# A change to a kernel

A Trainium2 kernel in raw Bass. Each change is traced through the code before it is run; then its result is given, and at the end why.

## The inputs

From the reference program:

~~~python
kernel_name = 'mk_flamingo_gated_d1_seqx_r8_f0e491'
~~~

The reference program's inputs, by name, type and shape:

~~~text
x: float32 [4, 256, 256]
ctx_512: float32 [4, 256, 64]
g_xattn: float32 [1]
g_ffn: float32 [1]
L0_xattn_q_norm_w: float32 [256]
L0_xattn_k_norm_w: float32 [64]
L0_xattn_w_out: float32 [256, 256]
L0_ffn_wq: float32 [256, 2048]
L0_ffn_bq: float32 [2048]
L0_ffn_wk: float32 [256, 2048]
L0_ffn_bk: float32 [2048]
L0_ffn_wv: float32 [256, 2048]
L0_ffn_bv: float32 [2048]
L0_ffn_wo: float32 [2048, 256]
L0_ffn_bo: float32 [256]
L0_ffn_ln1_w: float32 [256]
L0_ffn_ln1_b: float32 [256]
L0_ffn_ln2_w: float32 [256]
L0_ffn_ln2_b: float32 [256]
L0_ffn_w_gate: float32 [256, 4]
L0_ffn_we1: float32 [4, 256, 256]
L0_ffn_be1: float32 [4, 256]
L0_ffn_we2: float32 [4, 256, 256]
L0_ffn_be2: float32 [4, 256]
~~~

## The kernel

This version passes the check below. Parts that the changes do not touch are left out, as marked.

~~~python
from contextlib import ExitStack
import numpy as np
import concourse.bass as bass
from concourse import mybir
F32 = mybir.dt.float32
F32R = mybir.dt.float32r
BF16 = mybir.dt.bfloat16
I32 = mybir.dt.int32
ALU = mybir.AluOpType
ACT = mybir.ActivationFunctionType
AX = mybir.AxisListType
P = 128
B, S, D = 4, 256, 256
NT = B * S // P
KT = D // P
XH, XG, XD = 16, 4, 16
XS = 8
XP = 12
VP = 32
TLAG, VLAG = 3, 5
H, HD = 16, 128
NP = H // 2
U = 2 * B
NU = NP * U
LEAD = 6
E, I, IT = 4, 256, 2
NE = E * IT
WE_CUT = (KT * E * I + NE * D) // NP
BIG = 1e30
EPS = 1e-5
RSQRT_SEED = 1597463007.0
C_ID, C_MASK, C_XCOS, C_XSIN, C_RCOSQ, C_RSINQ, C_RCOSK, C_RSINK, C_TIE = 0, 128, 384, 416, 448, 704, 960, 1216, 1472
C_END = 1488
B_BQ, B_BK, B_L1W, B_L1B, B_L2W, B_L2B, B_BE1, B_END = 0, 16, 32, 34, 36, 38, 40, 48
R_QW, R_KW, R_BO, R_GX, R_GF, R_END = 0, 256, 320, 576, 577, 578
W_Q, W_K, W_V = 0, 1, 2
def build_kernel(nc, x, ctx_in, cst, cols, rows, bv, wqkv, wo, w_out_t, w_gate, be2, we, out):
    with ExitStack() as stack:
        def sb(name, shape, dt=F32):
            return stack.enter_context(nc.sbuf_tensor(name, shape, dt))
        def ps(name, shape=(P, 512), dt=F32):
            return stack.enter_context(nc.psum_tensor(name, list(shape), dt))
        def sem(name):
            return stack.enter_context(nc.semaphore(name))
# ... lines 45 to 50 left out
        bv_sb = sb("bv_sb", [P, H * HD])
# ... lines 52 to 74 left out
        QT = room[:, 0:4 * NT * P].rearrange("p (c n) -> p c n", c=4)
# ... lines 76 to 78 left out
        V = sb("V", [P, NT, 256])
# ... lines 80 to 83 left out
        PR = probs[:, 0:2, :]
# ... lines 85 to 95 left out
        G = sb("G", [P, 2, 512])
        GH = o_parts[:, :, :].rearrange("p m (k n) -> p m k n", k=IT)
        GL = qk_parts[:, :, :].rearrange("p m (k n) -> p m k n", k=IT)
# ... lines 99 to 101 left out
        kpack = V[:, :, :].rearrange("p t n -> p (t n)").bitcast(BF16).rearrange("p (n s d) -> p n s d", s=XS, d=XD)
        qpack = bv_sb[:, :].bitcast(BF16).rearrange("p (x t h s d) -> p x t h s d", x=2, t=2, h=8, s=XS)
        kT = yacc[:, :, :].rearrange("p t n -> p (t n)").bitcast(BF16).rearrange("p (b g n) -> p b g n", b=B, g=XG)
        qT = qk_room[:, :, :].rearrange("p a n -> p (a n)").bitcast(BF16).rearrange("p (x t h n) -> p x t h n", x=2, t=2, h=8)
        v_slots = room[:, 0:NT * XG * VP].rearrange("p (n d) -> p n d", d=VP)
        oT = V[:, 0:2, :]
        WC = sb("WC", [P, 2, 2, P])
        WS = sb("WS", [P, 2, 2, P])
        qf, qf2, qr = G[:, 0, 0:256], G[:, 0, 256:512], G[:, 1, 0:256]
        on = sb("on", [P, 2, D])
# ... lines 112 to 114 left out
        WKC = sb("WKC", [P, 2, 64])
        WKS = sb("WKS", [P, 2, 64])
# ... lines 117 to 121 left out
        bank = [ps(f"bank{n}") for n in range(8)]
        S_B = bank[0:2]
        PT_B = bank[2:4]
        O_B = bank[4:6]
        ident = cst_sb[:, C_ID:C_ID + P]
        ident_bf = bf_sb[:, 0:P]
        mask_bf = bf_sb[:, P:2 * P]
        names = """d_x0 d_x1 d_x2 d_x3 d_ctx d_cst d_rope d_cols d_rows d_bv d_wout d_small d_wqkv d_wo d_we d_sw0 d_sw1 d_out
        bf_ready dve_seq pool_seq ssk_done wtab_ready va_ready qn_ready q_parts qpack_ready kpack_ready
        m6_pe m7_pe m6_free m7_free s_pe s_max st_pe s_exp pv_pe oT_ready o_pe o_done tanh_done
        nh_ready yacc_init hT_ready hH_ready h_ready we_half we_ready
        wqk_ready wqk_half wqk_bias wv_ready wv_half wo_ready wo_half b_recip c_gmax c_gexp c_gdiff chunk_pe chunk_f chunk_cos chunk_sw rope_done split_high split_low
        b_s b_max b_exp b_norm b_pt b_ptcopy b_pv b_oH b_oL b_wo b_yadd v_pe v_ready
        c_nh c_tr c_hT c_hH c_h c_logit c_comb c_combT_pe c_combT c_be c_init c_mid c_gelu c_gH c_gL c_exp_pe c_acc c_fin"""
        s = {n: sem(n) for n in names.split()}
        def wait(eng, name, value):
            eng.wait_ge(s[name], value)
        x_v = x.rearrange("b (t p) d -> p (b t) d", p=P)
        ctx_v = ctx_in.rearrange("b (t p) d -> p (b t) d", p=P)
        out_v = out.rearrange("b (t p) d -> p (b t) d", p=P)
        def piece(k):
            g, j = divmod(k, 3)
            return (g, 0, [4 * g + n for n in range(4)]) if j == 0 else (g, 1, [4 * g + 2 * (j - 1) + n for n in range(2)])
        def block_of(z):
            return ((0, 0), (0, 1), (1, 1))[z]
        M6, M7 = [("Q", 0, 0, 0), ("Q", 0, 0, 1)], [("K", b) for b in range(B)]
        for b in range(B):
            M6 += [("Q", b, 1, 0), ("Q", b, 1, 1)] + ([("OT", b - 1)] if b else [])
            M6 += [("Q", b + 1, 0, 0), ("Q", b + 1, 0, 1)] if b + 1 < B else []
            M7 += [("PJ", b), ("NT", b)]
        M6 += [("OT", B - 1)]
        m6 = {e: n for n, e in enumerate(M6)}
        m7 = {e: n for n, e in enumerate(M7)}
        NPX = XP * B
        def steps(eng, step, peeled=1):
            for j in range(U):
                step(0, j)
            with eng.Fori(1, NP - peeled) as i:
                for j in range(U):
                    step(i, j)
            for i in range(NP - peeled, NP):
                for j in range(U):
                    step(i, j)
            for j in range(4):
                step(NP, j)
        def unit(i, j, lag):
            if not isinstance(i, int):
                return True
            return 0 <= U * i + j - lag < NU
        def chunk_at(j):
            return (j + LEAD) % 4, (j + LEAD) // 4 % 2
        def v_event(i, j):
            return j % 2 == 1 and (not isinstance(i, int) or (i < NP and 2 < B * i + (j + 3) // 2 < B * NP))
        def to_split(c, g):
            v = QT[:, c, 512 * g:512 * (g + 1)]
            if c % 2:
                return (v, *(k_split[:, m, c // 2, 512 * g:512 * (g + 1)] for m in range(2)))
            return (v.rearrange("p (b t n) -> p b t n", b=2, t=2)[:, :, 1, :], *(q_split[:, m, c // 2, 2 * g:2 * g + 2, :] for m in range(2)))
        def roped_low(eng, n, c, g):
            eng.wait_ge(s["split_high"], n + 1)
            v, high, low = to_split(c, g)
            eng.tensor_tensor(low, v, high.bitcast(F32), ALU.subtract).then_inc(s["split_low"], 1)
        h2T = qk_room[:, :, :].rearrange("p a n -> p (a n)").rearrange("p (k n) -> p k n", k=KT)
        second_nh = (nh, on)
        def output_bank(m):
            return bank[5 if isinstance(m, int) and m == NU // 2 - 1 else 7]
        def out_bank(m, hf):
            return bank[(6, 2)[m % 2] + hf]
        bank_bf = [bank[n][:, :].bitcast(BF16) for n in (6, 7)]
        block = stack.enter_context(nc.Block())
        @block.sync
        def _(sp):
            for b in range(B):
                sp.dma_start(x_sb[:, 2 * b:2 * b + 2, :], x_v[:, 2 * b:2 * b + 2, :]).then_inc(s[f"d_x{b}"], 16)
                if b == 0:
                    sp.dma_start(cst_sb[:, 0:C_RCOSQ], cst[:, 0:C_RCOSQ]).then_inc(s["d_cst"], 16)
            sp.dma_start(cols_sb[:, :], cols).then_inc(s["d_cols"], 16)
            sp.dma_start(cst_sb[:, C_RCOSQ:C_END], cst[:, C_RCOSQ:C_END]).then_inc(s["d_rope"], 16)
            sp.dma_start(stg[:, :, :, :], wqkv[0]).then_inc(s["d_wqkv"], 16)
            sp.dma_start(stgo[:, :, :], wo[0]).then_inc(s["d_wo"], 16)
            sp.dma_start(w_out_sb[:, :, :], w_out_t).then_inc(s["d_wout"], 16)
            sp.dma_start(stge[:, :], we[0]).then_inc(s["d_we"], 16)
            sp.dma_start(w_gate_sb[:, :, :], w_gate).then_inc(s["d_small"], 16)
            sp.dma_start(be2_sb[:, :], be2).then_inc(s["d_small"], 16)
            sp.wait_ge(s["wv_ready"], 1)
            sp.wait_ge(s["wqk_ready"], 4)
            sp.dma_start(stg[:, :, :, :], wqkv[1]).then_inc(s["d_wqkv"], 16)
            sp.wait_ge(s["wo_ready"], 1)
            sp.dma_start(stgo[:, :, :], wo[1]).then_inc(s["d_wo"], 16)
            sp.wait_ge(s["m6_pe"], m6["Q", B - 1, 1, 1] + 1)
            sp.dma_start(bv_sb[:, :], bv.to_broadcast([P, H * HD])).then_inc(s["d_bv"], 16)
            def swap(n, q):
                sp.wait_ge(s["chunk_f"], n + 1)
                sp.dma_start(qk_sw[0:64, q, :], qk_f[64:128, q, :]).then_inc(s[f"d_sw{q}"], 16)
                sp.dma_start(qk_sw[64:128, q, :], qk_f[0:64, q, :]).then_inc(s[f"d_sw{q}"], 16)
            for n in range(LEAD):
                swap(n, n % 2)
            def step(i, j):
                if unit(i, j, -LEAD):
                    swap(U * i + j + LEAD, j % 2)
            steps(sp, step)
            for b in range(B):
                sp.wait_ge(s["c_fin"], b + 1)
                sp.dma_start(out_v[:, 2 * b:2 * b + 2, :], yacc[:, 2 * b:2 * b + 2, :]).then_inc(s["d_out"], 16)
            sp.wait_ge(s["d_out"], 16 * B)
        @block.gpsimd
        def _(pool):
            seq = [0]
            def link(ins):
                seq[0] += 1
                ins.then_inc(s["pool_seq"], 1)
                pool.wait_ge(s["pool_seq"], seq[0])
            link(pool.memset(room[:, 0:NT * XG * VP], 0.0))
            pool.memset(v_slots[:, :, XD:XD + 1], 1.0).then_inc(s["va_ready"], 1)
            pool.wait_ge(s["d_rows"], 16)
            pool.wait_ge(s["d_cst"], 16)
            for t in range(2):
                def table(col, heads):
                    return cst_sb[:, col + t * XD:col + (t + 1) * XD].unsqueeze(1).to_broadcast([P, heads, XD])
# ... lines 241 to 254 left out
                    last = pool.tensor_tensor(ws[:, :, 8:16], w[:, :, 0:8], sn[:, :, 8:16], ALU.mult)
            link(last)
            def prep(b, X):
                if X == 0:
                    pool.wait_ge(s["qn_ready"], b + 1)
                if b:
                    pool.wait_ge(s["m6_pe"], m6["Q", b - 1, X, 1] + 1)
                qv = qn[:, :, X * P:(X + 1) * P]
                q4 = qv.rearrange("p t (h d) -> p t h d", d=XD)
                g4 = qf2[:, :].rearrange("p (t h d) -> p t h d", t=2, d=XD)
                w4 = WS[:, X, :, :].rearrange("p t (h d) -> p t h d", d=XD)
                pool.tensor_tensor(qf[:, :].rearrange("p (t n) -> p t n", t=2), qv, WC[:, X, :, :], ALU.mult)
                for t in range(2):
# ... lines 268 to 280 left out
            def low_qk(c, p):
                r, k = divmod(c, 2)
                col = B_BQ + 16 * k + 2 * p + r
                pool.tensor_copy(qk_bias[:, c:c + 1], cols_sb[:, bass.ds(col, 1)]).then_inc(s["wqk_bias"], 1)
                pool.wait_ge(s["wqk_half"], 4 * p + c + 1)
                pool.tensor_tensor(wqkL[:, c], stg[:, k, :, r * HD:(r + 1) * HD], wqkH[:, c].bitcast(F32),
                                   ALU.subtract).then_inc(s["wqk_ready"], 1)
            def low_v(p):
                pool.wait_ge(s["wv_half"], p + 1)
                pool.tensor_tensor(wvL[:, :, :], stg[:, W_V, :, :], wvH[:, :, :].bitcast(F32), ALU.subtract).then_inc(s["wv_ready"], 1)
            def low_o(p):
                pool.wait_ge(s["wo_half"], p + 1)
                pool.tensor_tensor(woL[:, :, :], stgo[:, :, :], woH[:, :, :].bitcast(F32), ALU.subtract).then_inc(s["wo_ready"], 1)
            prep(0, 0)
            prep(0, 1)
            pool.wait_ge(s["d_ctx"], 16)
            for b in range(B):
                if b == 0:
                    pool.wait_ge(s["va_ready"], 1)
                pool.tensor_copy(v_slots[:, 2 * XG * b:2 * XG * (b + 1), 0:XD], ctx_sb[:, 2 * b:2 * b + 2, :].rearrange("p t (g d) -> p (t g) d", d=XD)).then_inc(s["va_ready"], 1)
            prep(1, 0)
            prep(1, 1)
# ... lines 303 to 305 left out
            prep(3, 1)
            pool.wait_ge(s["d_wqkv"], 16)
            pool.wait_ge(s["d_cols"], 16)
            for c in range(4):
                r, k = divmod(c, 2)
# ... lines 311 to 313 left out
            low_v(0)
            pool.wait_ge(s["d_wo"], 16)
            pool.tensor_copy(woH[:, :, :], stgo[:, :, :]).then_inc(s["wo_half"], 1)
            low_o(0)
            def hidden_low(b):
                pool.wait_ge(s["hH_ready"], b + 1)
                cut = slice(256 * b, 256 * (b + 1))
                pool.tensor_tensor(hL[:, :, cut], hT[:, :, :], hH[:, :, cut].bitcast(F32), ALU.subtract).then_inc(s["h_ready"], 1)
                pool.wait_ge(s["nh_ready"], b + 1)
                y = yacc[:, 2 * b:2 * b + 2, :]
                pool.tensor_tensor(y, y, rows_sb[:, R_BO:R_BO + D].unsqueeze(1).to_broadcast([P, 2, D]), ALU.add).then_inc(s["yacc_init"], 1)
            def rope_sin(sw_count, q, k):
                pool.wait_ge(s[f"d_sw{q}"], sw_count)
                col = C_RSINK if k else C_RSINQ
                v = qk_sw[:, q, :].rearrange("p (b t) -> p b t", b=2)
                pool.tensor_tensor(v, v, cst_sb[:, col:col + 256].unsqueeze(1).to_broadcast([P, 2, 256]), ALU.mult).then_inc(s["chunk_sw"], 1)
            for b in range(B - 1):
                hidden_low(b)
            pool.wait_ge(s["d_rope"], 16)
            for n in range(LEAD):
                rope_sin(32 * (n // 2 + 1), n % 2, n % 2)
# ... lines 335 to 356 left out
            def hidden_low2(b):
                pool.wait_ge(s["c_hH"], b + 1)
                cut = slice(256 * b, 256 * (b + 1))
                pool.tensor_tensor(hL[:, :, cut], h2T[:, :, cut], hH[:, :, cut].bitcast(F32), ALU.subtract).then_inc(s["c_h"], 1)
            def middle_low(n):
                pool.wait_ge(s["c_gH"], n + 1)
                pool.tensor_tensor(GL[:, (n // 2) % 2, n % 2, :], G[:, n % 2, :], GH[:, (n // 2) % 2, n % 2, :].bitcast(F32),
                                   ALU.subtract).then_inc(s["c_gL"], 1)
# ... lines 365 to 371 left out
        def _(act):
            act.dma_start(ctx_sb[:, :, :], ctx_v).then_inc(s["d_ctx"], 16)
            act.dma_start(rows_sb[:, :], rows.to_broadcast([P, R_END])).then_inc(s["d_rows"], 16)
            act.wait_ge(s["d_ctx"], 16)
            for t in range(NT):
                ins = act.activation(kf2[:, t, :], ctx_sb[:, t, :], ACT.Square, accum_out=small[:, 8 + t:9 + t])
                ins.then_inc(s["ssk_done"], 1)
            act.wait_ge(s["d_rows"], 16)
            act.activation(small[:, 96:98], rows_sb[:, R_GX:R_GX + 2], ACT.Tanh).then_inc(s["tanh_done"], 1)
            def q_evac(b, X, t):
                n = m6["Q", b, X, t]
                act.wait_ge(s["m6_pe"], n + 1)
                if b:
                    act.wait_ge(s["st_pe"], XP * (b - 1) + 6 * (X + 1))
                act.activation(qT[:, X, t, :, :].rearrange("p h n -> p (h n)"), bank_bf[0][:, :], ACT.Copy).then_inc(s["m6_free"], 1)
            def o_evac(b):
                act.wait_ge(s["m6_pe"], m6["OT", b] + 1)
                act.activation(onT[:, :, :, :].rearrange("p k t n -> p (k t n)"), bank[6][:, :], ACT.Copy).then_inc(s["m6_free"], 1)
            def h_high(b):
                act.wait_ge(s["hT_ready"], b + 1)
                act.activation(hH[:, :, 256 * b:256 * (b + 1)], hT[:, :, :], ACT.Copy).then_inc(s["hH_ready"], 1)
            def oT_evac(m):
                act.wait_ge(s["pv_pe"], 3 * m + 3)
                if m >= 2:
                    act.wait_ge(s["o_pe"], m - 1)
                act.activation(oT[:, m % 2, :], bank[4][:, 0:256], ACT.Copy).then_inc(s["oT_ready"], 1)
            def x_exp(p):
                act.wait_ge(s["st_pe"], p + 1)
                if p >= 4:
                    act.wait_ge(s["pv_pe"], p - 3)
                act.activation(probs[:, p % 4, :], PT_B[p % 2][:, :], ACT.Exp).then_inc(s["s_exp"], 1)
            q_evac(0, 0, 0)
            q_evac(0, 0, 1)
            for p in range(NPX + VLAG):
                b, k = divmod(p, XP)
                if p < NPX:
                    if k in (3, 4):
                        q_evac(b, 1, k - 3)
                    if k == 8 and b:
                        o_evac(b - 1)
                    if k in (9, 10) and b + 1 < B:
                        q_evac(b + 1, 0, k - 9)
                if TLAG <= p < NPX + TLAG:
                    x_exp(p - TLAG)
                if k == 7 and b >= 2:
                    h_high(b - 2)
                if p >= 7 and p % 3 == 1:
                    oT_evac((p - 7) // 3)
            h_high(B - 2)
            o_evac(B - 1)
            def chunk_out(n, q, c, guard):
                act.wait_ge(s["chunk_pe"], n + 1)
                if guard:
                    act.wait_ge(s["rope_done"], n - 1)
                act.activation(qk_f[:, q, :], O_B[q][:, :], ACT.Identity, bias=qk_bias[:, c:c + 1]).then_inc(s["chunk_f"], 1)
            def roped_high(n, c, g):
                act.wait_ge(s["rope_done"], n + 1)
                v, high, _ = to_split(c, g)
                act.activation(high, v, ACT.Copy).then_inc(s["split_high"], 1)
            act.wait_ge(s["wqk_bias"], 4)
            for n in range(LEAD):
# ... lines 433 to 437 left out
            def step(i, j):
                T = U * i + j
# ... lines 440 to 456 left out
                if unit(i, j, 1):
                    act.wait_ge(s["b_pt"], T)
                    if unit(i, j, 3):
                        act.wait_ge(s["b_pv"], T - 2)
                    act.activation(PTs[:, 1 - q, 0:384], bank[2][:, 0:384], ACT.Copy).then_inc(s["b_ptcopy"], 1)
                if unit(i, j, 2):
                    act.wait_ge(s["b_pv"], T - 1)
                    if unit(i, j, 6):
                        act.wait_ge(s["b_wo"], 4 * i + (j - 2) // 2 - 1)
                    act.activation(oH[:, ((j - 2) // 2) % 2, q, :], bank[3][:, 0:256], ACT.Copy).then_inc(s["b_oH"], 1)
                if unit(i, j, -LEAD):
                    roped_high(U * i + j + 4, j % 4, (j + 4) // 4 % 2)
                if more and j < 4:
                    if j == 0:
                        act.wait_ge(s["d_wqkv"], 16 * (i + 2))
                    r, k = divmod(j, 2)
                    act.activation(wqkH[:, j], stg[:, k, :, r * HD:(r + 1) * HD], ACT.Copy).then_inc(s["wqk_half"], 1)
                if j == 3 and not (isinstance(i, int) and (i == 0 or i >= NP)):
                    act.wait_ge(s["d_wo"], 16 * (i + 1))
                    act.wait_ge(s["b_wo"], 4 * i)
                    act.activation(woH[:, :, :], stgo[:, :, :], ACT.Copy).then_inc(s["wo_half"], 1)
                if more and j == 4:
                    act.wait_ge(s["v_pe"], 4 * i + 4)
# ... lines 480 to 494 left out
            def hidden_high2(b):
                act.wait_ge(s["c_hT"], b + 1)
                act.activation(hH[:, :, 256 * b:256 * (b + 1)], h2T[:, :, 256 * b:256 * (b + 1)], ACT.Copy).then_inc(s["c_hH"], 1)
# ... lines 498 to 519 left out
        def _(dve):
            seq = [0]
            def link(ins):
                seq[0] += 1
                ins.then_inc(s["dve_seq"], 1)
                dve.wait_ge(s["dve_seq"], seq[0])
            def rsqrt_seed(v, y, h):
                dve.tensor_scalar(y.bitcast(I32), v.bitcast(I32), -0.5, RSQRT_SEED, ALU.mult, ALU.add)
                link(dve.tensor_scalar(h, v, -0.5, None, ALU.mult))
            def rsqrt_step(h, y, t, n):
                if n <= 2:
                    for c in range(n):
                        ins = dve.tensor_scalar(t[:, c:c + 1], y[:, c:c + 1], y[:, c:c + 1], h[:, c:c + 1], ALU.mult, ALU.mult)
                    link(ins)
                else:
                    link(dve.tensor_tensor(t, y, y, ALU.mult))
                    link(dve.tensor_tensor(t, t, h, ALU.mult))
                link(dve.scalar_tensor_tensor(y, t, 1.5, y, ALU.add, ALU.mult))
            dve.wait_ge(s["d_cst"], 16)
            dve.tensor_copy(ident_bf, ident)
            dve.tensor_scalar(mask_bf, cst_sb[:, C_MASK + P:C_MASK + 2 * P], -1.0, None, ALU.mult).then_inc(s["bf_ready"], 1)
            SM = lambda a, n: small[:, a:a + n]
            q_scale = lambda n: 32 + n if n < 2 else 54 + n
            def stats(first, last):
                for t in range(first, last):
                    if t % 2 == 0:
                        dve.wait_ge(s[f"d_x{t // 2}"], 16)
                    ins = dve.bn_stats(bnst[:, t, :], x_sb[:, t, :])
                link(ins)
                for t in range(first, last):
                    ins = dve.bn_aggr(mv[:, t, :], bnst[:, t, :])
                link(ins)
# ... lines 552 to 558 left out
            def norm_q(b):
                if b:
                    dve.wait_ge(s["q_parts"], 2 * b)
                for t in range(2):
                    n = 2 * b + t
                    ins = dve.tensor_scalar(qn[:, t, :], x_sb[:, n, :], mv[:, n, 0:1], small[:, q_scale(n):q_scale(n) + 1], ALU.subtract, ALU.mult)
                ins.then_inc(s["qn_ready"], 1)
# ... lines 566 to 584 left out
            dve.tensor_copy(kpack[:, :, 3:6, :], kpack[:, :, 0:3, :])
            dve.tensor_copy(kpack[:, :, 6:8, :], kpack[:, :, 0:2, :]).then_inc(s["kpack_ready"], 1)
            def pack(b, X):
                dve.wait_ge(s["q_parts"], 2 * b + X + 1)
                v = qpack[:, X, :, :, :, :].rearrange("p t h s d -> p (t h) s d")
                dve.tensor_copy(v[:, :, 1, :], v[:, :, 0, :])
                dve.tensor_copy(v[:, :, 2, :], v[:, :, 0, :])
                dve.tensor_copy(v[:, :, 4, :], v[:, :, 3, :])
                dve.tensor_copy(v[:, :, 5, :], v[:, :, 3, :])
                dve.tensor_copy(v[:, :, 7, :], v[:, :, 6, :]).then_inc(s["qpack_ready"], 1)
            def k_out(b):
                dve.wait_ge(s["m7_pe"], m7["K", b] + 1)
                dve.tensor_copy(kT[:, b, :, :].rearrange("p g n -> p (g n)"), bank_bf[1][:, :]).then_inc(s["m7_free"], 1)
            k_out(0)
            pack(0, 0)
            stats(2, NT)
            k_out(1)
            link(dve.tensor_scalar(SM(48, 6), mv[:, 2:NT, 1], 1.0 + EPS, EPS * EPS, ALU.mult, ALU.add))
            rsqrt_seed(SM(48, 6), SM(56, 6), SM(124, 6))
            rsqrt_step(SM(124, 6), SM(56, 6), SM(130, 6), 6)
            k_out(2)
            rsqrt_step(SM(124, 6), SM(56, 6), SM(130, 6), 6)
            k_out(3)
            def norm_out(m):
                b, g = divmod(m, XG)
                dve.wait_ge(s["o_pe"], m + 1)
                if g == 0 and b:
                    dve.wait_ge(s["m6_pe"], m6["OT", b - 1] + 1)
                o = bank[5][:, 0:256].rearrange("p (t h d) -> p t h d", t=2, h=4)
                r = rden[:, m % 2, :, :]
                dve.reciprocal(r.unsqueeze(3), o[:, :, :, XD:XD + 1]).then_inc(s["o_done"], 1)
                dve.wait_ge(s["o_done"], 2 * m + 1)
                ins = dve.tensor_tensor(on[:, :, 64 * g:64 * (g + 1)].rearrange("p t (h d) -> p t h d", d=XD), o[:, :, :, 0:XD],
                                        r.unsqueeze(3).to_broadcast([P, 2, 4, XD]), ALU.mult)
                ins.then_inc(s["o_done"], 1)
            def residual(b, phase):
                v, y, h, w = SM(112, 4), SM(116, 4), SM(120, 4), SM(136, 4)
                xb = x_sb[:, 2 * b:2 * b + 2, :]
                if phase == 0:
                    dve.wait_ge(s["m7_pe"], m7["PJ", b] + 1)
                    dve.wait_ge(s["tanh_done"], 1)
                    ins = dve.scalar_tensor_tensor(xb.rearrange("p t n -> p (t n)"), bank[7][:, :], small[:, 96:97],
                                                   xb.rearrange("p t n -> p (t n)"), ALU.mult, ALU.add)
                    ins.then_inc(s["m7_free"], 1)
                if phase == 1:
                    dve.wait_ge(s["m7_free"], m7["PJ", b] + 1)
                    for t in range(2):
                        ins = dve.bn_stats(bnst[:, t, :], x_sb[:, 2 * b + t, :])
# ... lines 633 to 642 left out
                if phase == 5:
# ... lines 644 to 646 left out
                    if b:
                        dve.wait_ge(s["m7_pe"], m7["NT", b - 1] + 1)
                    for t in range(2):
                        n = 2 * b + t
                        ins = dve.tensor_scalar(nh[:, t, :], x_sb[:, n, :], mv[:, n, 0:1], y[:, 2 + t:3 + t], ALU.subtract, ALU.mult)
                    ins.then_inc(s["nh_ready"], 1)
            def affine(b, dst, bank_n, w, bias):
                for k in range(KT):
                    ins = dve.tensor_scalar(dst[:, k, :], bank[bank_n][:, 256 * k:256 * (k + 1)], cols_sb[:, w + k:w + k + 1],
                                            cols_sb[:, bias + k:bias + k + 1], ALU.mult, ALU.add)
                return ins
            def hidden_t(b):
                dve.wait_ge(s["m7_pe"], m7["NT", b] + 1)
                if b == 0:
                    dve.wait_ge(s["d_cols"], 16)
                else:
                    dve.wait_ge(s["h_ready"], b)
                ins = affine(b, hT, 7, B_L1W, B_L1B)
                ins.then_inc(s["m7_free"], 1)
                dve.wait_ge(s["m7_free"], m7["NT", b] + 1)
                dve.memset(small[:, 110:111], 0.0).then_inc(s["hT_ready"], 1)
            def x_max(p):
                b, k = divmod(p, XP)
                g, t, heads = piece(k)
                m, z = divmod(p, 3)
                a = (0, 4, 6)[z]
                dve.wait_ge(s["s_pe"], p + 1)
                if z == 0 and m >= 3:
                    dve.wait_ge(s["st_pe"], 3 * (m - 2))
                dve.tensor_reduce(nxm[:, m % 3, a:a + len(heads)], S_B[p % 2][:, :].rearrange("p (h n) -> p h n", h=len(heads)),
                                  AX.X, ALU.max, negate=True).then_inc(s["s_max"], 1)
# ... lines 678 to 700 left out
            def rope_cos(n, q, c, cols_):
                dve.wait_ge(s["chunk_f"], n + 1)
                col = C_RCOSK if c % 2 else C_RCOSQ
                dve.tensor_tensor(QT[:, c, cols_].rearrange("p (b t) -> p b t", b=2), qk_f[:, q, :].rearrange("p (b t) -> p b t", b=2),
                                  cst_sb[:, col:col + 256].unsqueeze(1).to_broadcast([P, 2, 256]), ALU.mult).then_inc(s["chunk_cos"], 1)
            def rope_add(n, q, c, cols_):
                dve.wait_ge(s["chunk_sw"], n + 1)
                dve.wait_ge(s["chunk_cos"], n + 1)
                dve.tensor_tensor(QT[:, c, cols_], QT[:, c, cols_], qk_sw[:, q, :], ALU.add).then_inc(s["rope_done"], 1)
            def v_out(m, b, p):
                dve.wait_ge(s["v_pe"], m + 1)
                bias = bv_sb[:, bass.ds(256 * p, 256)].unsqueeze(1).to_broadcast([P, 2, 256])
                dve.tensor_tensor(V[:, 2 * b:2 * b + 2, :], bank[6][:, :].rearrange("p (t n) -> p t n", t=2), bias, ALU.add).then_inc(s["v_ready"], 1)
# ... lines 714 to 759 left out
            def second_t(b):
                dve.wait_ge(s["c_tr"], b + 1)
                affine(b, h2T[:, :, 256 * b:256 * (b + 1)], 4, B_L2W, B_L2B).then_inc(s["c_hT"], 1)
            def o_low(T, j):
                dve.wait_ge(s["b_oH"], T - 1)
                h = oH[:, ((j - 2) // 2) % 2, j % 2, :]
                dve.tensor_tensor(oL[:, ((j - 2) // 2) % 2, j % 2, :], bank[3][:, 0:256], h.bitcast(F32), ALU.subtract).then_inc(s["b_oL"], 1)
            def maxima(i, j):
                T, q = U * i + j, j % 2
                dve.wait_ge(s["b_s"], T + 1)
                if unit(i, j, 2):
                    dve.wait_ge(s["b_exp"], 2 * (T - 1))
                dve.memset(small[:, 111:112], 0.0)
                dve.tensor_tensor_reduce(sm[:, q, 0:P], S_B[q][:, 0:P], cst_sb[:, C_MASK + P:C_MASK + 256], 1.0, 3e38,
                                         ALU.add, ALU.min, nm[:, q, 0:1])
                dve.tensor_tensor_reduce(sm[:, q, P:3 * P], S_B[q][:, P:3 * P], cst_sb[:, C_MASK:C_MASK + 256], 1.0, 3e38,
                                         ALU.add, ALU.min, nm[:, q, 1:2]).then_inc(s["b_max"], 1)
# ... lines 777 to 785 left out
            def step(i, j):
                T = U * i + j
# ... lines 788 to 888 left out
                        xb = x_sb[:, 2 * b:2 * b + 2, :].rearrange("p t n -> p (t n)")
                        dve.scalar_tensor_tensor(y, y, small[:, 97:98], xb, ALU.mult, ALU.add).then_inc(s["c_fin"], 1)
        @block.tensor
        def _(pe):
            pe.wait_ge(s["bf_ready"], 1)
            pe.wait_ge(s["d_cst"], 16)
            pe.wait_ge(s["kpack_ready"], 1)
            def k_turn(b):
                if b:
                    pe.wait_ge(s["m7_free"], b)
                for g in range(XG):
                    for t in range(2):
                        ins = pe.transpose(bank_bf[1][:, (2 * g + t) * P:(2 * g + t + 1) * P],
                                           kpack[:, (2 * b + t) * XG + g, :, :].rearrange("p s d -> p (s d)"), ident_bf)
                ins.then_inc(s["m7_pe"], 1)
            def q_turn(b, X, t):
                n = m6["Q", b, X, t]
                pe.wait_ge(s["qpack_ready"], 2 * b + X + 1)
                if n:
                    pe.wait_ge(s["m6_free"], n)
                for h in range(8):
                    ins = pe.transpose(bank_bf[0][:, h * P:(h + 1) * P], qpack[:, X, t, h, :, :].rearrange("p s d -> p (s d)"), ident_bf)
                ins.then_inc(s["m6_pe"], 1)
            def out_turn(b):
                n = m6["OT", b]
                pe.wait_ge(s["o_done"], 2 * XG * (b + 1))
                pe.wait_ge(s["m6_free"], n)
                for k in range(KT):
                    for t in range(2):
                        ins = pe.transpose(bank[6][:, (2 * k + t) * P:(2 * k + t + 1) * P], on[:, t, k * P:(k + 1) * P], ident)
                ins.then_inc(s["m6_pe"], 1)
            def out_project(b):
                n = m7["PJ", b]
                pe.wait_ge(s["m6_free"], m6["OT", b] + 1)
                pe.wait_ge(s["m7_free"], n)
                if b == 0:
                    pe.wait_ge(s["d_wout"], 16)
                for t in range(2):
                    for k in range(KT):
                        ins = pe.matmul(bank[7][:, 256 * t:256 * (t + 1)], onT[:, k, t, :], w_out_sb[:, k, :], start=(k == 0), stop=(k == 1))
                ins.then_inc(s["m7_pe"], 1)
            def norm_turn(b):
                n = m7["NT", b]
                pe.wait_ge(s["nh_ready"], b + 1)
                pe.wait_ge(s["m7_free"], n)
                for k in range(KT):
                    for t in range(2):
                        ins = pe.transpose(bank[7][:, (2 * k + t) * P:(2 * k + t + 1) * P], nh[:, t, k * P:(k + 1) * P], ident)
                ins.then_inc(s["m7_pe"], 1)
            def x_scores(p):
                b, k = divmod(p, XP)
                g, t, heads = piece(k)
                width = P * (t + 1)
                pe.wait_ge(s["m6_free"], m6["Q", b, k // 6, 1] + 1)
                if k == 0:
                    pe.wait_ge(s["m7_free"], b + 1)
                if p >= 2:
                    pe.wait_ge(s["s_max"], p - 1)
                for n, h in enumerate(heads):
                    pe.matmul(S_B[p % 2][:, n * width:(n + 1) * width], qT[:, h // 8, t, h % 8, :], kT[:, b, g, 0:width], start=True, stop=False)
                    ins = pe.matmul(S_B[p % 2][:, (n + 1) * width - P:(n + 1) * width], ident_bf, mask_bf, start=False, stop=True)
                ins.then_inc(s["s_pe"], 1)
            def x_turned(p):
                b, k = divmod(p, XP)
                m, z = divmod(p, 3)
                g, h = k // 3, 4 * (k // 3)
                kt, t = block_of(z)
                pe.wait_ge(s["s_max"], 3 * m + (1 if z == 0 else 3))
                if p >= 2:
                    pe.wait_ge(s["s_exp"], p - 1)
                by_head = PT_B[p % 2][:, :].rearrange("p (h n) -> p h n", h=4)
                pe.matmul(by_head, kT[:, b, g, kt * P:(kt + 1) * P], qT[:, h // 8, t, h % 8:h % 8 + 4, :], start=True, stop=False)
                if kt == t:
                    pe.matmul(by_head, mask_bf, ident_bf.unsqueeze(1).to_broadcast([P, 4, P]), start=False, stop=False)
                for n in range(4):
                    ins = pe.matmul(PT_B[p % 2][:, n * P:(n + 1) * P], nxm[:, m % 3, 4 * t + n:4 * t + n + 1].to_broadcast([P, P]), ident_bf,
                                    start=False, stop=(n == 3))
                ins.then_inc(s["st_pe"], 1)
            def x_values(p):
                b, k = divmod(p, XP)
# ... lines 969 to 979 left out
            def o_turn(m):
                pe.wait_ge(s["oT_ready"], m + 1)
                if m:
                    pe.wait_ge(s["o_done"], 2 * m)
                for t in range(2):
                    ins = pe.transpose(bank[5][:, t * P:(t + 1) * P], oT[:, m % 2, t * P:(t + 1) * P], ident)
                ins.then_inc(s["o_pe"], 1)
            k_turn(0)
            q_turn(0, 0, 0)
            k_turn(1)
            q_turn(0, 0, 1)
            k_turn(2)
            k_turn(3)
            for p in range(NPX + VLAG):
                b, k = divmod(p, XP)
                if p < NPX:
                    x_scores(p)
                    if k in (3, 4):
                        q_turn(b, 1, k - 3)
                    if k == 8 and b:
                        out_turn(b - 1)
                    if k == 9 and b:
                        out_project(b - 1)
                    if k in (9, 10) and b + 1 < B:
                        q_turn(b + 1, 0, k - 9)
                if TLAG <= p < NPX + TLAG:
                    x_turned(p - TLAG)
                if k == 5 and b >= 2:
                    norm_turn(b - 2)
                if p >= 9 and p % 3 == 0:
                    o_turn((p - 9) // 3)
# ... lines 1011 to 1013 left out
            def three(outp, pairs):
                n = 3 * len(pairs)
                m = 0
                for (aH, aL), (bH, bL) in pairs:
                    for l, r in ((aH, bL), (aL, bH), (aH, bH)):
                        ins = pe.matmul(outp, l, r, start=(m == 0), stop=(m == n - 1))
                        m += 1
                return ins
            def project_qk(n, q, c, g, guard):
                if guard:
                    pe.wait_ge(s["chunk_f"], n - 1)
                cut = slice(512 * g, 512 * (g + 1))
                three(O_B[q][:, :], [((wqkH[:, c, k, :], wqkL[:, c, k, :]), (hH[:, k, cut], hL[:, k, cut])) for k in range(KT)]).then_inc(s["chunk_pe"], 1)
            def project_v(m, b, guard):
                if guard:
                    pe.wait_ge(s["v_ready"], m)
                for t in range(2):
                    cut = slice((2 * b + t) * P, (2 * b + t + 1) * P)
                    ins = three(bank[6][:, 256 * t:256 * (t + 1)], [((hH[:, k, cut], hL[:, k, cut]), (wvH[:, k, :], wvL[:, k, :])) for k in range(KT)])
                ins.then_inc(s["v_pe"], 1)
# ... lines 1034 to 1036 left out
            project_qk(0, 0, 0, 0, False)
            o_turn(NPX // 3 - 1)
            out_turn(B - 1)
            project_qk(1, 1, 1, 0, False)
            out_project(B - 1)
            pe.wait_ge(s["wv_ready"], 1)
            pe.wait_ge(s["m6_free"], len(M6))
            project_v(0, 0, False)
            project_qk(2, 0, 2, 0, True)
            project_v(1, 1, True)
            project_qk(3, 1, 3, 0, True)
            norm_turn(B - 1)
            def scores(i, j):
                T = U * i + j
                b, r = j // 2, j % 2
                pe.wait_ge(s["split_low"], U * i + 4 * (j // 4) + 2 * r + 2)
                if unit(i, j, 2):
                    pe.wait_ge(s["b_max"], T - 1)
                first = slice(256 * b, 256 * b + P)
                pe.matmul(S_B[j % 2][:, 0:P], QT[:, 2 * r, first], QT[:, 2 * r + 1, first], start=True, stop=True)
                three(S_B[j % 2][:, P:3 * P], [([q_split[:, m, r, b, :] for m in range(2)],
                                                [k_split[:, m, r, 256 * b:256 * (b + 1)] for m in range(2)])]).then_inc(s["b_s"], 1)
            pe.wait_ge(s["h_ready"], 3)
            project_v(2, 2, True)
            pe.wait_ge(s["m7_free"], len(M7))
            pe.wait_ge(s["h_ready"], B)
            project_qk(4, 0, 0, 1, True)
            scores(0, 0)
            project_qk(5, 1, 1, 1, True)
            def step(i, j):
                T = U * i + j
# ... lines 1068 to 1108 left out
            def second_turn(b):
                pe.wait_ge(s["c_nh"], b + 1)
                if b:
                    pe.wait_ge(s["c_hT"], b)
                for k in range(KT):
                    for t in range(2):
                        ins = pe.transpose(bank[4][:, (2 * k + t) * P:(2 * k + t + 1) * P], second_nh[b % 2][:, t, k * P:(k + 1) * P], ident)
                ins.then_inc(s["c_tr"], 1)
            def step_and_turns(i, j):
                step(i, j)
                if isinstance(i, int) and i == NP and j in (1, 3):
                    second_turn(j // 2)
            steps(pe, step_and_turns)
            def middle_part(n, first, size):
                c, m = divmod(n, NE)
                cut = slice(512 * c + first, 512 * c + first + size)
                return three(bank[n % 2][:, first:first + size],
                             [((we1H[:, k, m * P:(m + 1) * P], we1L[:, k, m * P:(m + 1) * P]), (hH[:, k, cut], hL[:, k, cut])) for k in range(KT)])
            def middle(n):
                if n >= 2:
                    pe.wait_ge(s["c_gelu"], n - 1)
                if n == NE:
                    pe.wait_ge(s["c_h"], B)
                middle_part(n, 0, 512).then_inc(s["c_mid"], 1)
# ... lines 1133 to 1189 left out
    def angles(width):
        inv = f(1.0) / f(10000.0) ** (np.arange(0, width, 2, dtype=f) / f(width))
        a = np.arange(S, dtype=f)[:, None] * inv[None, :].astype(f)
        return np.cos(a).astype(f), np.sin(a).astype(f)
# ... lines 1194 to 1206 left out
def kernel(**inputs):
# ... lines 1208 to 1211 left out
    def kxn(m, n):
        return m.reshape(n, P, *m.shape[1:]).swapaxes(0, 1)
    def col(v):
        return v.reshape(-1, P).T
    def pairs(m):
        return m.reshape(KT, P, NP, 256).transpose(2, 1, 0, 3)
# ... lines 1218 to 1236 left out
    for name, v in arrays.items():
        args.append(nc.dram_tensor(name, v.shape, mybir.dt.from_np(v.dtype), kind="ExternalInput").ap())
    args.append(nc.dram_tensor("out_y", (B, S, D), F32, kind="ExternalOutput").ap())
# ... lines 1240 to 1243 left out
~~~

## The check

Each version is built for the chip and then run in the instruction-level simulator with its race detector on. The run must end, and the outputs must be finite and agree with the reference within bounds. A version can fail by a data race, a semaphore race, a deadlock, NaN or inf, wrong values, a read of memory that it has not written, or a refusal by the build. The simulator fills memory that was never written with NaN and refuses most reads of bytes that still belong to an earlier tile.

## Change 1, to the kernel above

~~~diff
--- before.py
+++ after.py
@@ -126,7 +126,7 @@
         ident = cst_sb[:, C_ID:C_ID + P]
         ident_bf = bf_sb[:, 0:P]
         mask_bf = bf_sb[:, P:2 * P]
-        names = """d_x0 d_x1 d_x2 d_x3 d_ctx d_cst d_rope d_cols d_rows d_bv d_wout d_small d_wqkv d_wo d_we d_sw0 d_sw1 d_out
+        names = """d_x0 d_x1 d_x2 d_x3 d_ctx d_cst d_rope d_cols d_rows d_bv d_wout d_small d_wqkv d_wo d_we d_sw0 d_sw1 d_kT d_qT d_out
         bf_ready dve_seq pool_seq ssk_done wtab_ready va_ready qn_ready q_parts qpack_ready kpack_ready
         m6_pe m7_pe m6_free m7_free s_pe s_max st_pe s_exp pv_pe oT_ready o_pe o_done tanh_done
         nh_ready yacc_init hT_ready hH_ready h_ready we_half we_ready
@@ -144,14 +144,12 @@
             return (g, 0, [4 * g + n for n in range(4)]) if j == 0 else (g, 1, [4 * g + 2 * (j - 1) + n for n in range(2)])
         def block_of(z):
             return ((0, 0), (0, 1), (1, 1))[z]
-        M6, M7 = [("Q", 0, 0, 0), ("Q", 0, 0, 1)], [("K", b) for b in range(B)]
+        M7 = [(e, b) for b in range(B) for e in ("PJ", "NT")]
+        m7 = {e: n for n, e in enumerate(M7)}
+        TURNS = [(0, 0)]
         for b in range(B):
-            M6 += [("Q", b, 1, 0), ("Q", b, 1, 1)] + ([("OT", b - 1)] if b else [])
-            M6 += [("Q", b + 1, 0, 0), ("Q", b + 1, 0, 1)] if b + 1 < B else []
-            M7 += [("PJ", b), ("NT", b)]
-        M6 += [("OT", B - 1)]
-        m6 = {e: n for n, e in enumerate(M6)}
-        m7 = {e: n for n, e in enumerate(M7)}
+            TURNS += [(b, 1)] + ([(b + 1, 0)] if b + 1 < B else [])
+        q_turned = {e: 32 * (n + 1) for n, e in enumerate(TURNS)}
         NPX = XP * B
         def steps(eng, step, peeled=1):
             for j in range(U):
@@ -187,7 +185,6 @@
             return bank[5 if isinstance(m, int) and m == NU // 2 - 1 else 7]
         def out_bank(m, hf):
             return bank[(6, 2)[m % 2] + hf]
-        bank_bf = [bank[n][:, :].bitcast(BF16) for n in (6, 7)]
         block = stack.enter_context(nc.Block())
         @block.sync
         def _(sp):
@@ -203,12 +200,27 @@
             sp.dma_start(stge[:, :], we[0]).then_inc(s["d_we"], 16)
             sp.dma_start(w_gate_sb[:, :, :], w_gate).then_inc(s["d_small"], 16)
             sp.dma_start(be2_sb[:, :], be2).then_inc(s["d_small"], 16)
+            def k_turn(b):
+                for t in range(2):
+                    n = XG * (2 * b + t)
+                    sp.dma_start_transpose(kT[:, b, :, t * P:(t + 1) * P], kpack[:, n:n + XG, :, :].rearrange("p g s d -> p (g s d)")).then_inc(s["d_kT"], 16)
+            sp.wait_ge(s["kpack_ready"], 1)
+            k_turn(0)
+            for n, (b, X) in enumerate(TURNS):
+                sp.wait_ge(s["qpack_ready"], 2 * b + X + 1)
+                if b:
+                    sp.wait_ge(s["st_pe"], XP * (b - 1) + 6 * (X + 1))
+                for t in range(2):
+                    sp.dma_start_transpose(qT[:, X, t, :, :], qpack[:, X, t, :, :, :].rearrange("p h s d -> p (h s d)")).then_inc(s["d_qT"], 16)
+                if n == 0:
+                    for later in range(1, B):
+                        k_turn(later)
             sp.wait_ge(s["wv_ready"], 1)
             sp.wait_ge(s["wqk_ready"], 4)
             sp.dma_start(stg[:, :, :, :], wqkv[1]).then_inc(s["d_wqkv"], 16)
             sp.wait_ge(s["wo_ready"], 1)
             sp.dma_start(stgo[:, :, :], wo[1]).then_inc(s["d_wo"], 16)
-            sp.wait_ge(s["m6_pe"], m6["Q", B - 1, 1, 1] + 1)
+            sp.wait_ge(s["d_qT"], q_turned[B - 1, 1])
             sp.dma_start(bv_sb[:, :], bv.to_broadcast([P, H * HD])).then_inc(s["d_bv"], 16)
             def swap(n, q):
                 sp.wait_ge(s["chunk_f"], n + 1)
@@ -258,7 +270,7 @@
                 if X == 0:
                     pool.wait_ge(s["qn_ready"], b + 1)
                 if b:
-                    pool.wait_ge(s["m6_pe"], m6["Q", b - 1, X, 1] + 1)
+                    pool.wait_ge(s["d_qT"], q_turned[b - 1, X])
                 qv = qn[:, :, X * P:(X + 1) * P]
                 q4 = qv.rearrange("p t (h d) -> p t h d", d=XD)
                 g4 = qf2[:, :].rearrange("p (t h d) -> p t h d", t=2, d=XD)
@@ -378,14 +390,8 @@
                 ins.then_inc(s["ssk_done"], 1)
             act.wait_ge(s["d_rows"], 16)
             act.activation(small[:, 96:98], rows_sb[:, R_GX:R_GX + 2], ACT.Tanh).then_inc(s["tanh_done"], 1)
-            def q_evac(b, X, t):
-                n = m6["Q", b, X, t]
-                act.wait_ge(s["m6_pe"], n + 1)
-                if b:
-                    act.wait_ge(s["st_pe"], XP * (b - 1) + 6 * (X + 1))
-                act.activation(qT[:, X, t, :, :].rearrange("p h n -> p (h n)"), bank_bf[0][:, :], ACT.Copy).then_inc(s["m6_free"], 1)
             def o_evac(b):
-                act.wait_ge(s["m6_pe"], m6["OT", b] + 1)
+                act.wait_ge(s["m6_pe"], b + 1)
                 act.activation(onT[:, :, :, :].rearrange("p k t n -> p (k t n)"), bank[6][:, :], ACT.Copy).then_inc(s["m6_free"], 1)
             def h_high(b):
                 act.wait_ge(s["hT_ready"], b + 1)
@@ -400,17 +406,11 @@
                 if p >= 4:
                     act.wait_ge(s["pv_pe"], p - 3)
                 act.activation(probs[:, p % 4, :], PT_B[p % 2][:, :], ACT.Exp).then_inc(s["s_exp"], 1)
-            q_evac(0, 0, 0)
-            q_evac(0, 0, 1)
             for p in range(NPX + VLAG):
                 b, k = divmod(p, XP)
                 if p < NPX:
-                    if k in (3, 4):
-                        q_evac(b, 1, k - 3)
                     if k == 8 and b:
                         o_evac(b - 1)
-                    if k in (9, 10) and b + 1 < B:
-                        q_evac(b + 1, 0, k - 9)
                 if TLAG <= p < NPX + TLAG:
                     x_exp(p - TLAG)
                 if k == 7 and b >= 2:
@@ -592,24 +592,17 @@
                 dve.tensor_copy(v[:, :, 4, :], v[:, :, 3, :])
                 dve.tensor_copy(v[:, :, 5, :], v[:, :, 3, :])
                 dve.tensor_copy(v[:, :, 7, :], v[:, :, 6, :]).then_inc(s["qpack_ready"], 1)
-            def k_out(b):
-                dve.wait_ge(s["m7_pe"], m7["K", b] + 1)
-                dve.tensor_copy(kT[:, b, :, :].rearrange("p g n -> p (g n)"), bank_bf[1][:, :]).then_inc(s["m7_free"], 1)
-            k_out(0)
             pack(0, 0)
             stats(2, NT)
-            k_out(1)
             link(dve.tensor_scalar(SM(48, 6), mv[:, 2:NT, 1], 1.0 + EPS, EPS * EPS, ALU.mult, ALU.add))
             rsqrt_seed(SM(48, 6), SM(56, 6), SM(124, 6))
             rsqrt_step(SM(124, 6), SM(56, 6), SM(130, 6), 6)
-            k_out(2)
             rsqrt_step(SM(124, 6), SM(56, 6), SM(130, 6), 6)
-            k_out(3)
             def norm_out(m):
                 b, g = divmod(m, XG)
                 dve.wait_ge(s["o_pe"], m + 1)
                 if g == 0 and b:
-                    dve.wait_ge(s["m6_pe"], m6["OT", b - 1] + 1)
+                    dve.wait_ge(s["m6_pe"], b)
                 o = bank[5][:, 0:256].rearrange("p (t h d) -> p t h d", t=2, h=4)
                 r = rden[:, m % 2, :, :]
                 dve.reciprocal(r.unsqueeze(3), o[:, :, :, XD:XD + 1]).then_inc(s["o_done"], 1)
@@ -892,36 +885,20 @@
         def _(pe):
             pe.wait_ge(s["bf_ready"], 1)
             pe.wait_ge(s["d_cst"], 16)
-            pe.wait_ge(s["kpack_ready"], 1)
-            def k_turn(b):
+            def out_turn(b):
+                pe.wait_ge(s["o_done"], 2 * XG * (b + 1))
                 if b:
-                    pe.wait_ge(s["m7_free"], b)
-                for g in range(XG):
-                    for t in range(2):
-                        ins = pe.transpose(bank_bf[1][:, (2 * g + t) * P:(2 * g + t + 1) * P],
-                                           kpack[:, (2 * b + t) * XG + g, :, :].rearrange("p s d -> p (s d)"), ident_bf)
-                ins.then_inc(s["m7_pe"], 1)
-            def q_turn(b, X, t):
-                n = m6["Q", b, X, t]
-                pe.wait_ge(s["qpack_ready"], 2 * b + X + 1)
-                if n:
-                    pe.wait_ge(s["m6_free"], n)
-                for h in range(8):
-                    ins = pe.transpose(bank_bf[0][:, h * P:(h + 1) * P], qpack[:, X, t, h, :, :].rearrange("p s d -> p (s d)"), ident_bf)
-                ins.then_inc(s["m6_pe"], 1)
-            def out_turn(b):
-                n = m6["OT", b]
-                pe.wait_ge(s["o_done"], 2 * XG * (b + 1))
-                pe.wait_ge(s["m6_free"], n)
+                    pe.wait_ge(s["m6_free"], b)
                 for k in range(KT):
                     for t in range(2):
                         ins = pe.transpose(bank[6][:, (2 * k + t) * P:(2 * k + t + 1) * P], on[:, t, k * P:(k + 1) * P], ident)
                 ins.then_inc(s["m6_pe"], 1)
             def out_project(b):
                 n = m7["PJ", b]
-                pe.wait_ge(s["m6_free"], m6["OT", b] + 1)
-                pe.wait_ge(s["m7_free"], n)
-                if b == 0:
+                pe.wait_ge(s["m6_free"], b + 1)
+                if b:
+                    pe.wait_ge(s["m7_free"], n)
+                else:
                     pe.wait_ge(s["d_wout"], 16)
                 for t in range(2):
                     for k in range(KT):
@@ -939,9 +916,10 @@
                 b, k = divmod(p, XP)
                 g, t, heads = piece(k)
                 width = P * (t + 1)
-                pe.wait_ge(s["m6_free"], m6["Q", b, k // 6, 1] + 1)
+                if k % 6 == 0:
+                    pe.wait_ge(s["d_qT"], q_turned[b, k // 6])
                 if k == 0:
-                    pe.wait_ge(s["m7_free"], b + 1)
+                    pe.wait_ge(s["d_kT"], 32 * (b + 1))
                 if p >= 2:
                     pe.wait_ge(s["s_max"], p - 1)
                 for n, h in enumerate(heads):
@@ -984,24 +962,14 @@
                 for t in range(2):
                     ins = pe.transpose(bank[5][:, t * P:(t + 1) * P], oT[:, m % 2, t * P:(t + 1) * P], ident)
                 ins.then_inc(s["o_pe"], 1)
-            k_turn(0)
-            q_turn(0, 0, 0)
-            k_turn(1)
-            q_turn(0, 0, 1)
-            k_turn(2)
-            k_turn(3)
             for p in range(NPX + VLAG):
                 b, k = divmod(p, XP)
                 if p < NPX:
                     x_scores(p)
-                    if k in (3, 4):
-                        q_turn(b, 1, k - 3)
                     if k == 8 and b:
                         out_turn(b - 1)
                     if k == 9 and b:
                         out_project(b - 1)
-                    if k in (9, 10) and b + 1 < B:
-                        q_turn(b + 1, 0, k - 9)
                 if TLAG <= p < NPX + TLAG:
                     x_turned(p - TLAG)
                 if k == 5 and b >= 2:
@@ -1040,7 +1008,7 @@
             project_qk(1, 1, 1, 0, False)
             out_project(B - 1)
             pe.wait_ge(s["wv_ready"], 1)
-            pe.wait_ge(s["m6_free"], len(M6))
+            pe.wait_ge(s["m6_free"], B)
             project_v(0, 0, False)
             project_qk(2, 0, 2, 0, True)
             project_v(1, 1, True)
~~~

### Trace

1. The diff in order, without judgement.
 - Names: adds `d_kT`, `d_qT`.
 - Schedules: drops "Q" and "K" from the event lists. `M7` is now PJ, NT per batch. `TURNS` is (0,0),(0,1),(1,0),(1,1),(2,0),(2,1),(3,0),(3,1), with `q_turned` 32, 64, ..., 256.
 - Drops `bank_bf` (banks 6 and 7 viewed as bf16).
 - SP: 8 transposing DMAs kpack→kT and 16 qpack→qT. The `bv_sb` load now waits on `d_qT`.
 - Pool `prep`: its reuse wait on qpack moves to `d_qT`.
 - ACT: `q_evac` is removed and `o_evac` is renumbered.
 - DVE: `k_out` is removed and the `norm_out` wait is renumbered.
 - PE: `k_turn`, `q_turn` are removed; `out_turn`, `out_project` and the pre-`project_v` wait are renumbered, and the waits in `x_scores` move to `d_qT` and `d_kT`.

2. Do the transposes give the old layout? With XG=4, `kpack` is [P, 32, 8, 16] bf16, which is 8 KiB, exactly V. For `n = XG * (2 * b + t)` the source is [128, 512] and the destination `kT[:, b, :, t * P:(t + 1) * P]` is [128, 4, 128]. The old code put group g, half t at column `(2 * g + t) * P`, which is kT[b, g, t*128...]. A block transpose by 128 columns gives the same cells. For q, the source is [128, 1024] and the destination [128, 8, 128], matching the old `h * P` blocks. The layout agrees.

3. Are the operands legal? The Trainium skill's DMA page asks for a transpose issued from SP or ACT, a 2-byte type, an SBUF destination, a partition count that is a multiple of 16 and 32-byte alignment. SP, bf16, SBUF, 128 partitions and offsets of 256 bytes all fit. All transposes are issued from SP, so there is one stream. How the builder treats a 3-D destination is not shown. No refusal follows from the printed lines.

4. PSUM counts. Bank 6 is now first used by `out_turn(0)`, which needs no free wait. `out_turn(b)` waits `m6_free` ≥ b, and `o_evac(b)` gives increment b+1 after `m6_pe` ≥ b+1. `norm_out` at g=0 waits `m6_pe` ≥ b, which is `out_turn(b-1)` done, and that protects `on`. Before `project_v`, `m6_free` ≥ 4 is all four. Bank 7: `out_project(b)` waits `m7_free` ≥ 2b, `norm_turn(b)` ≥ 2b+1, and the final wait is len(M7)=8. PE order: PJ0 at p=21, NT0 at p=29, PJ1 at p=33. Increments come from `residual` phase 0 and `hidden_t`, in that order. Consistent.

5. Can SP deadlock in the TURNS loop? It sits before the second weight load, but the first loads are issued ahead of it. Turn (1,0) needs `qpack_ready` 3 and `st_pe` 6; `x_turned(5)` runs on PE at p=8, before `x_scores(12)` waits 96 on `d_qT`. Turn (1,1) needs `st_pe` 12, from p=14; its user is p=18. Turn (3,1) needs 12*2+12=36, from `x_turned(35)` at p=38; its user is p=42. Pool `prep(2,0)` waits 96, supplied by turn (1,0), which needs only early work. The positions of `pack` inside the DVE loop are left out; no cycle shows in the printed lines.

6. Overwrite hazards. `oT = V[:, 0:2, :]` shares bytes with kpack of batch 0 (8 groups × 256 bytes = 2 KiB). ACT's `oT_evac(0)` follows `pv_pe` ≥ 3, behind `x_scores(0)`, which waited `d_kT` ≥ 32. So both the read of kT and this overwrite are safe if that wait means that the batch 0 transposes are done. `bv_sb` shares bytes with qpack; its load waits for 256, which is every q increment, so that one is safe.

7. Does `pe.wait_ge(s["d_kT"], 32 * (b + 1))` mean batch b has landed? Increments: `k_turn(0)` issues two DMAs, +16 each. SP then waits only `qpack_ready` ≥ 1 (DVE's `pack(0, 0)`), issues two q transposes, and runs `for later in range(1, B): k_turn(later)`. No wait on `d_kT` stands on SP, so up to eight DMAs are in flight on one semaphore. At b=0 the threshold is 32, yet 128 is the total. The Trainium skill's DMA page says that completion is not FIFO per issuing engine, and that with two DMAs in flight on one semaphore a wait can pass early because the later DMA's engine completions fill the count. Taken alone, the `d_kT` increments could make 32 as, say, 16 + 10 + 6, with the last six from `k_turn(1)`. Is some other chain forcing `k_turn(0)` first? `qpack_ready` comes from Pool's `prep` and DVE's `pack`, neither of which waits on `d_kT`. Neither of these does.

8. Same question for `d_qT`. Turn (0,1) is issued after `qpack_ready` ≥ 2, and `prep(0, 1)` has no `d_qT` wait because its wait stands under `if b:`. The place of `pack(0, 1)` is left out, so the printed lines do not rule out that turn (0,0) and turn (0,1) are in flight together, while PE's `x_scores(0)` and Pool's `prep(1, 0)` both wait for 32. If so, those 32 could be mixed. A middle turn: (1,0) needs `qpack_ready` 3, behind `prep(1,0)` waiting 32, and `st_pe` 6, behind `x_scores(0)`. `st_pe` 6 does not require 64, though: `x_turned(5)` uses X=0 heads only, and PE waits 64 first at k=6. PE order places `x_scores(6)` ahead of `x_turned(5)` (p=8), so 64 is reached before turn (1,0). No printed line orders the first pair.

9. How the older code treats this: `d_x0`..`d_x3` are separate for back-to-back loads, `d_cst` and `d_rope` are separate, the second `d_wqkv` load follows `wqk_ready`/`wv_ready`, and `d_small` and `d_out` are shared by concurrent transfers; the printed `d_out` wait asks for the full total. `swap` uses of one `d_sw` are gated through `chunk_f` and `rope_done`. Waiting on a partial total of concurrent transfers appears only in the new lines.

10. Weighing. Layout, operand shapes, bank counts and SP progress hold as far as printed. The likely fault is the partial-total wait on `d_kT` (32 of 128, eight DMAs with no `d_kT` wait on SP) and perhaps on `d_qT` (32, if turn (0,1) can be in flight too). It is structural and does not depend on timing for a detector that tracks which increments can satisfy a wait. The data race on kT that would follow is secondary, since the wait itself is met first. The forecast is a semaphore race at the first `d_kT`/`d_qT` waits; the remaining doubts are whether the detector orders transfers of one queue, and the builder's view of the transpose.

Verdict before the run: it fails with a semaphore race (chance of passing: 27 in 100).

### Result

The version passed the check. It also gave the right result on a Trainium2 chip.

## Why change 1 passed

A near version failed with a data race:

~~~text
RaceCondition: Single-core race (core 0)
WRITE(bv_sb) without proper synchronization with prior op READ(bv_sb) that updates d_qT to 240, but this WRITE only waited on d_qT >= 224. Both are SDMA packets (numbered per (queue, engine) ring, over the whole run, in the order their producers registered them): prior is packets on HWDGE queue of SP (qSPDynamicHW) engines 0,1,2,3,4,5,6,7,8,9,10,11,12,13,14,15 (#35 on engine 0); current is packets on HWDGE queue of SP (qSPDynamicHW) engines 0,1,2,3,4,5,6,7,8,9,10,11,12,13,14,15 (#39 on engine 0): the two DMAs spray these bytes over their engines differently (or the simulator does not know whic [cut]
[cut]
~~~

From that version to this one:

~~~diff
--- before.py
+++ after.py
@@ -221,4 +221,5 @@
             sp.wait_ge(s["wo_ready"], 1)
             sp.dma_start(stgo[:, :, :], wo[1]).then_inc(s["d_wo"], 16)
+            sp.wait_ge(s["d_qT"], q_turned[B - 1, 1])
             sp.dma_start(bv_sb[:, :], bv.to_broadcast([P, H * HD])).then_inc(s["d_bv"], 16)
             def swap(n, q):
~~~

Removing the PE transposes makes DMAs the last readers of `qpack`, which is `bv_sb` viewed as bf16. SP later overwrites those bytes with the `bv` load, and issue order on SP holds that write back only within one ring, while the message says that the two DMAs spray these bytes over their engines differently or that the simulator cannot tell. The code that closes this is `sp.wait_ge(s["d_qT"], q_turned[B - 1, 1])`: eight turns of two DMAs give 16 × 16 = 256, the whole total, so no mixture of increments can meet it early. The old kernel waited on `m6_pe` instead.

The near version lacks only that line. Its message names the write to `bv_sb` against a read that updates `d_qT` to 240, the fifteenth DMA, with only 224 known. The 224 likely reaches SP through `st_pe` ≥ 36: `x_turned(35)` follows `x_scores(36)`, which waits `q_turned[3, 0]` = 224.

The Trainium skill's DMA page says that later completions can fill such a count on a chip. With that order page and checker need not differ here, though one correct chip run alone would not show it.

The trace in hindsight. Step 10 went wrong, resting on step 7. It called the fault "structural" for a detector that tracks which increments can satisfy a wait, and forecast a semaphore race, though it listed "whether the detector orders transfers of one queue" as an open doubt. A hazard from the DMA page was taken for this kernel's without tracing the waits around it: `x_scores(0)` waits `d_qT` ≥ 32 ahead of `d_kT` ≥ 32, and turn (0,1) is gated through `pack(0, 1)`. The printed code offered one hint: in `x_scores` the `d_qT` wait stands ahead of the `d_kT` wait, and all these increments come from SP transposes in one fixed program order. It did not print the detector's rule.

Steps 7 and 8 leave that order out; the passing version still has those partial waits, and no failure from them appears in what is printed of the runs. Step 6 correctly closed the `bv_sb` reuse with 256.

To carry over. When DMAs replace engine instructions as readers of a reused buffer, check that the engine issuing the overwriting DMA knows the last of those reads complete, for example by a wait on their semaphore or through another engine's wait, unless each overwriting packet follows the reads of its bytes in the same ring. For a partial-total wait among same-queue DMAs, which the DMA page warns against, look for waits that put the later DMAs behind it or that already show the earlier ones complete, as here.
